# Gated linear attention with layer norms and a routed mixture of experts

A Trainium2 kernel in raw Bass, and a series of changes to it. Each change is traced through the code, then its result is given.

The kernel runs gated linear attention, a layer norm, top-4 routing over 16 experts with two shared expert chunks, and a second layer norm, for eight batches of 512 tokens. The five engines have separate instruction streams and are ordered only by counted semaphores. In the attention loop the tensor engine projects into PSUM banks, the scalar engine takes exponentials, gates and high halves, the vector engine makes the low halves, residual sums and routing steps, and GpSimd computes `rstd` and scatters token rows to `expert_in`. Pairs of 128-token tiles then pass through the experts in a ring of four buffers, and GpSimd gathers the rows of `expert_out` for `combine`, which adds them into `x_all`. The vector engine adds the shared experts with `add_shared`, takes statistics with `bn_stats`, and the scalar engine normalizes and stores the result.

## The inputs

The reference program's inputs, by name, type and shape:

~~~text
L0_attn_x: float32 [8, 512, 256]
L0_attn_Wq: float32 [256, 256]
L0_attn_bq: float32 [256]
L0_attn_Wk: float32 [256, 256]
L0_attn_bk: float32 [256]
L0_attn_Wv: float32 [256, 256]
L0_attn_bv: float32 [256]
L0_attn_Wg: float32 [256, 256]
L0_attn_bg: float32 [256]
L0_attn_Wo: float32 [256, 256]
L0_attn_bo: float32 [256]
L0_ffn_gate_w: float32 [16, 256]
L0_ffn_w1: float32 [16, 256, 128]
L0_ffn_w2: float32 [16, 128, 256]
L0_ffn_w3: float32 [16, 256, 128]
L0_ffn_ws1: float32 [256, 256]
L0_ffn_ws2: float32 [256, 256]
L0_ffn_ws3: float32 [256, 256]
~~~

## The kernel

This version passes the check below. Parts that the changes do not touch are left out, as marked.

~~~python
from contextlib import ExitStack
import concourse.bass as bass
from concourse import mybir
F32 = mybir.dt.float32
HI = mybir.dt.float16
LO = mybir.dt.bfloat16
U32 = mybir.dt.uint32
I32 = mybir.dt.int32
ALU = mybir.AluOpType
ACT = mybir.ActivationFunctionType
AX_X = mybir.AxisListType.X
P = 128
LN_EPS = 1e-5
HDIM = 16
GROUPS = 4
TOP_GROUPS = 2
TOP_K = 4
TAKEN = -1.0
FILLER = -2.0
GATING_STEPS = 16
GATE_SCALE = 64.0
SLOT_STEPS = 3
RANK_AT = 256
LIST_AT = 320
SUM_FROM = 3
GATHER_FROM = 21
GATHER_HEAD = 12
def attention_and_experts(nc: bass.Bass, x, Wq, bq, Wk, bk, Wv, bv, Wg, bg, Wo, bo,
                          gate_w, w1, w2, w3, ws1, ws2, ws3, plan_consts, out):
    NB, S, D = x.shape
    KC = D // P
    TT = S // P
    E, _, INTER = w1.shape
    SHARED = ws1.shape[1] // INTER
    NCH = SHARED + E
    PAIRS = NCH // 2
    NT = NB * TT
    PAIR = 2 * P
    MOST = NB * S // PAIR
    REGION = (MOST + 1) * PAIR
    SLOTS = PAIR + E * REGION
    NPAIR = NT * TOP_K // 2 + E
    CANDS = E * MOST // P
    RING = 4
    EARLY = NB - 1
    GROUPS_OF_PAIRS = NPAIR // RING
    FILLED = 16 * (1 + E)
    assert (P, KC, TT, E, INTER, SHARED) == (128, 2, 4, 16, 128, 2) and NPAIR == RING * GROUPS_OF_PAIRS
    assert NB == 8 and PAIRS == 9 and S == 512 and CANDS == 2 and GROUPS_OF_PAIRS == 2 * (NB + 2)
    def pairs_until(k):
        return TOP_K * P // PAIR * (k + 1) + E - 1
    W13 = 2 * KC * INTER
    WCOLS = W13 + D
    EG = E // GROUPS
    xs_dram = nc.dram_tensor("expert_in", (SLOTS, D), F32, kind="Internal").ap()
    ys_dram = nc.dram_tensor("expert_out", (NPAIR * PAIR, D), F32, kind="Internal").ap()
    with ExitStack() as ctx:
        def sb(name, shape, dt=F32):
            return ctx.enter_context(nc.sbuf_tensor(name, shape, dt))
        def bank(name):
            return ctx.enter_context(nc.psum_tensor(name, [P, 512], F32))
        def sem(name):
            return ctx.enter_context(nc.semaphore(name))
# ... lines 64 to 231 left out
        def late(i, n):
            return not isinstance(i, int) or i >= n
        block = ctx.enter_context(nc.Block())
        @block.sync
        def _(sp):
            def load_x(b):
                sp.dma_start(x_in[:, :, :], x[b].rearrange("(p t) d -> p t d", p=P)).then_inc(x_loaded, 16)
# ... lines 239 to 246 left out
            for k, w in enumerate((Wk, Wv, Wq, Wg)):
                sp.dma_start(wa_stage[:, :, k * D:(k + 1) * D],
                             w.rearrange("(c p) n -> p c n", p=P)).then_inc(wkv_loaded if k < 2 else wqg_loaded, 16)
            sp.dma_start(b_kv[:, D:], bv.partition_broadcast(P)).then_inc(small_loaded, 16)
            sp.dma_start(b_o[:, :], bo.partition_broadcast(P)).then_inc(small_loaded, 16)
            sp.dma_start(wo_sb[:, :, :], Wo.rearrange("(c p) n -> p c n", p=P)).then_inc(small_loaded, 16)
            sp.dma_start(gw_sb[:, :], gate_w).then_inc(small_loaded, 16)
            sp.dma_start(plan_sb[:, :], plan_consts).then_inc(small_loaded, 16)
            load_stage(0)
            def rows_of(dram, row):
                return dram[bass.ds(row, PAIR), :].rearrange("(p t) d -> p t d", p=P)
            def fill_end(i):
                row = sp.value_load(fill_row[0:1, i, :], min_val=0, max_val=SLOTS - PAIR)
                sp.dma_start(rows_of(xs_dram, row), end_zeros).then_inc(zero_filled, 16)
            def next_x(b):
                sp.wait_ge(x_biased, b)
                load_x(b)
            def next_stage(m):
                sp.wait_ge(we_lo_ready, m)
                load_stage(m)
# ... lines 267 to 287 left out
            for b in range(NB):
                sp.wait_ge(dispatched[b], 16 * TT * TOP_K)
            sp.wait_ge(zero_filled, FILLED)
            sp.wait_ge(kv_summed, NB)
# ... lines 292 to 300 left out
        def _(pool):
            pool.memset(ident[:, :], 0.0).then_inc(const_step, 1)
            pool.memset(head_mask[:, :, :], 0.5).then_inc(const_step, 1)
            pool.memset(earlier[:, :, :, :], 1.0).then_inc(const_step, 1)
# ... lines 305 to 321 left out
            pool.wait_ge(const_ready, 6)
            pool.wait_ge(small_loaded, 16 * 7)
            def rstd_of(ln):
                pool.wait_ge(mv_ready, ln + 1)
                if ln > NB:
                    pool.wait_ge(out_ready, ln - NB)
                pool.tensor_scalar(neg_mean[:, :], mv[:, :, 0], -1.0, None, ALU.mult)
                pool.tensor_tensor(var_eps[:, :], mv[:, :, 1], eps[:, :], ALU.add).then_inc(rstd_step, 1)
                pool.wait_ge(rstd_step, 2 * ln + 1)
                pool.tensor_tensor(rstd[:, :], var_eps[:, :], minus_half[:, :], ALU.pow).then_inc(rstd_step, 1)
                pool.wait_ge(rstd_step, 2 * ln + 2)
                pool.tensor_tensor(shift[:, :], neg_mean[:, :], rstd[:, :], ALU.mult).then_inc(rstd_ready, 1)
            def dispatch(some):
                for k, j in some:
                    b, t = k // TT, k % TT
                    if t == 0 and j == 0:
                        pool.wait_ge(slots_ready, b + 1)
                        pool.wait_ge(x1_ready, b + 1)
                    pool.indirect_dma_start(xs_dram, bass.IndirectOffsetOnAxis(ap=slots[:, b, t, j:j + 1], axis=0),
                                            x_all[:, b, t, :], None).then_inc(dispatched[b], 16)
            def product_done(step):
                if step % 2 == 0 or step < 4:
                    pool.wait_ge(h_ready, step // 2 + 1)
                else:
                    pool.wait_ge(ys_ready, step // 2 - 1)
            def gather(k):
                i = k % RING
                b, t = k // TT, k % TT
                for r in range(RING):
                    pool.wait_ge(ys_stored[r], 16 * ((pairs_until(k) - r + RING - 1) // RING))
                if k >= RING:
                    pool.wait_ge(combined, TOP_K * (k - RING + 1))
                for j in range(TOP_K):
                    n = TOP_K * k + j
                    if n == GATHER_HEAD + TT * TOP_K * b and 0 < b:
                        rstd_of(NB + b - 1)
                    step = 2 * GATHER_FROM + n
                    if step < 2 * NPAIR:
                        product_done(step)
                    pool.indirect_dma_start(y_got[i][:, j, :], None, ys_dram[0:pairs_until(k) * PAIR, :],
                                            bass.IndirectOffsetOnAxis(ap=result_of[:, b, t, j:j + 1], axis=0)
                                            ).then_inc(y_gathered[i], 16)
            rows = [(k, j) for k in range(NT) for j in range(TOP_K)]
            for b in range(3):
                rstd_of(b)
            sent = 0
            def send_after(done, count, n=1):
                nonlocal sent
                pool.wait_ge(done, count)
                dispatch(rows[sent:sent + n])
                sent += n
            for b in range(3, NB):
# ... lines 374 to 376 left out
                if b > 3:
                    rstd_of(b - 1)
                else:
                    send_after(wo_projected, 2 * b)
                send_after(kv_projected, TT * b + 4)
# ... lines 382 to 393 left out
                send_after(attended, KC * b + 2)
            for g in range(SHARED * EARLY):
                send_after(h1_ready, g + 1, 2)
                if g == 1:
                    rstd_of(NB - 1)
                else:
                    send_after(h3_ready, g + 1, 2)
                if g >= 4 and g % 2 == 1:
                    send_after(down_done, (g - 3) // 2, 1)
            dispatch(rows[sent:])
            pool.wait_ge(attended, KC * NB)
            pool.wait_ge(gated_ready, KC * NB)
            pool.wait_ge(zero_filled, FILLED)
            pool.wait_ge(results_ready, 1)
            for k in range(NT):
                gather(k)
            rstd_of(2 * NB - 1)
        @block.scalar
        def _(act):
            act.dma_start(b_kv[0:1, 0:D], bk.partition_broadcast(1)).then_inc(bk_loaded, 16)
            act.dma_start(b_q[:, :], bq.rearrange("(c p) -> p c", p=P), allow_slow_non_contiguous=True).then_inc(small_loaded, 16)
            act.dma_start(b_g[:, :], bg.rearrange("(c p) -> p c", p=P), allow_slow_non_contiguous=True).then_inc(small_loaded, 16)
            def xt_hi(b):
                for c in range(KC):
                    act.wait_ge(x_transposed, KC * b + c + 1)
                    act.activation(xT_hi[:, c, b, :], t_bank[c][:, :], ACT.Copy).then_inc(xt_hi_ready, 1)
            def x1t_hi(b):
                for c in range(KC):
                    act.wait_ge(x1_transposed, KC * b + c + 1)
                    act.activation(xT_hi[:, c, b, :], t_bank[c][:, :], ACT.Copy).then_inc(x1t_hi_ready, 1)
            def normalize_x1(b):
                act.wait_ge(rstd_ready, b + 1)
                for t in range(TT):
                    last = act.activation(x_all[:, b, t, :], x_all[:, b, t, :], ACT.Identity, bias=shift[:, t:t + 1],
                                          scale=rstd[:, t:t + 1])
                last.then_inc(x1_ready, 1)
            def split_hi(m):
                act.wait_ge(stage_loaded, 16 * 6 * (m + 1))
                act.activation(we_hi[:, 2 * m, :], stage[:, 0, :], ACT.Copy)
                act.activation(we_hi[:, 2 * m + 1, :], stage[:, 1, :], ACT.Copy).then_inc(we_hi_ready, 1)
            def routing_exp(b):
                act.wait_ge(gating_step, GATING_STEPS * b + 3)
                act.activation(r_exp[:, :, :], r_sub[:, :, :], ACT.Exp, scale=1.0 / GATE_SCALE).then_inc(r_exp_ready, 1)
            def take_kv(b, t, prev):
                act.wait_ge(kv_projected, TT * b + t + 1)
                if prev:
                    act.wait_ge(kv_summed, b)
                values = kv[:, t, D:].rearrange("p (c n) -> p c n", c=KC)[:, :, 0:P]
                act.activation(kv[:, t, 0:D], kv_bank[t % 2][:, 0:D], ACT.Relu)
                act.activation(k_exp[:, t, :], kv_bank[t % 2][:, 0:D], ACT.Exp)
                act.activation(values, kv_bank[t % 2][:, D:].rearrange("p (c n) -> p c n", c=KC), ACT.Copy).then_inc(kv_taken, 1)
            def batch(b, prev, prev2, nxt, early=None, mid=None):
                take_kv(b, 0, prev)
                take_kv(b, 1, prev)
                if prev2:
                    routing_exp(b - 2)
                if early is not None:
                    split_hi(early)
                take_kv(b, 2, prev)
                take_kv(b, 3, prev)
                if nxt:
                    xt_hi(b + 1)
                if prev:
                    normalize_x1(b - 1)
                def q_parts(c):
                    act.wait_ge(q_projected, KC * b + c + 1)
                    if prev:
                        act.wait_ge(attended, KC * b)
                    elif c == 0:
                        act.wait_ge(gw_transposed, 1)
                        act.activation(gwT_hi, y_bank[0][:, 0:KC * E].rearrange("p (c e) -> p c e", c=KC),
                                       ACT.Copy, scale=GATE_SCALE).then_inc(gw_hi_ready, 1)
                    act.activation(q_fm[:, c, :], qg_bank[c][:, :], ACT.Relu, bias=b_q[:, c:c + 1])
                    if prev:
                        act.wait_ge(q_ready, KC * b)
                    act.activation(q_exp[:, c, :], qg_bank[c][:, :], ACT.Exp, bias=b_q[:, c:c + 1]).then_inc(q_exp_ready, 1)
                q_parts(0)
                q_parts(1)
                if prev:
                    x1t_hi(b - 1)
                if mid is not None:
                    split_hi(mid)
                for c in range(KC):
                    act.wait_ge(g_projected, KC * b + c + 1)
                    if prev:
                        act.wait_ge(gated_ready, KC * b)
                    else:
                        act.wait_ge(bias_heads_ready, 1)
                    act.activation(gate[:, c, :], qg_bank[c][:, :], ACT.Tanh, bias=half_b_g[:, c:c + 1], scale=0.5).then_inc(gate_ready, 1)
            xt_hi(0)
            act.wait_ge(wkv_loaded, 16 * 2)
            act.activation(wa_hi[:, :, 0:2 * D], wa_stage[:, :, 0:2 * D], ACT.Copy).then_inc(wa_hi_ready, 1)
            act.wait_ge(bk_loaded, 16)
            act.activation(bk_hi[:, :], b_kv[0:1, 0:D], ACT.Copy).then_inc(bk_hi_ready, 1)
            act.wait_ge(wqg_loaded, 16 * 2)
            act.activation(wa_hi[:, :, 2 * D:], wa_stage[:, :, 2 * D:], ACT.Copy).then_inc(wa_hi_ready, 1)
            act.wait_ge(small_loaded, 16 * 7)
            act.activation(half_b_g[:, :], b_g[:, :], ACT.Copy, scale=0.5).then_inc(b_g_halved, 1)
            act.wait_ge(b_g_halved, 1)
            batch(0, False, False, True, early=0)
            batch(1, True, False, True, mid=1)
            with act.Fori(2, 5) as b:
                batch(b, True, True, True, early=2 * b - 2, mid=2 * b - 1)
            batch(5, True, True, True, early=2 * 5 - 2)
            batch(6, True, True, True)
            batch(NB - 1, True, True, False)
            routing_exp(NB - 2)
            act.wait_ge(x_biased, NB)
            def shared(g):
                act.wait_ge(h1_ready, g + 1)
                if g > 0:
                    act.wait_ge(a_ready, g)
                act.activation(s_act, h_banks[g % 2][0][:, :], ACT.Silu).then_inc(silu_ready, 1)
                act.wait_ge(a_ready, g + 1)
                if g >= 2 * SHARED:
                    act.wait_ge(down_done, g // SHARED - 1)
                act.activation(a_hi[g % 4][:, :], a_act, ACT.Copy).then_inc(a_hi_ready, 1)
# ... lines 511 to 514 left out
            shared(2)
            routing_exp(NB - 1)
            for g in range(3, SHARED * EARLY):
                shared(g)
            def xst_hi(g, r):
# ... lines 520 to 524 left out
            def ys_copy(g, r, group):
                act.wait_ge(ys_ready, g + 1)
                if late(group, 1):
                    act.wait_ge(ys_stored[r], 16 * group)
                act.activation(ys[r][:, :, :], y_bank[r % 2][:, :].rearrange("p (t d) -> p t d", t=2),
                               ACT.Copy).then_inc(ys_copied, 1)
            def ys_store(g, r):
                act.wait_ge(ys_copied, g + 1)
                act.dma_start(ys_dram.rearrange("(g p t) d -> g p t d", t=2, p=P)[g],
                              ys[r][:, :, :]).then_inc(ys_stored[r], 16)
            def final_norm(b, t):
                if t == 0:
                    act.wait_ge(rstd_ready, NB + b + 1)
                    if late(b, 1):
                        act.wait_ge(out_stored, 16 * b)
                last = act.activation(o_sb[:, t, :], x_all[:, b, t, :], ACT.Identity, bias=shift[:, t:t + 1],
                                      scale=rstd[:, t:t + 1])
                if t == TT - 1:
                    last.then_inc(out_ready, 1)
            def store_out(b):
                act.wait_ge(out_ready, b + 1)
                act.dma_start(out[b].rearrange("(p t) d -> p t d", p=P), o_sb[:, :, :]).then_inc(out_stored, 16)
# ... lines 547 to 563 left out
            def two_groups(q, norm=None, store=None, last=False):
                for i in range(2 * RING):
                    pair(RING * q + i, i % RING, q + i // RING, not (last and i >= 2 * RING - 2))
                    if store is not None and i == 1:
                        store_out(store)
                    if norm is not None and i >= RING:
                        final_norm(norm, i - RING)
# ... lines 571 to 586 left out
            store_out(b)
            for g in range(SHARED * EARLY, SHARED * NB):
                shared(g)
            for n in range(b + 1, NB):
# ... lines 591 to 594 left out
        def _(dve):
# ... lines 596 to 603 left out
                    dve.tensor_tensor(xT_lo[:, c, b, :], t_bank[c][:, :], xT_hi[:, c, b, :],
                                      ALU.subtract).then_inc(x1t_lo_ready, 1)
            def apply_gate(b, has_prev):
                for c in range(KC):
                    dve.wait_ge(attended, KC * b + c + 1)
                    dve.wait_ge(gate_ready, KC * b + c + 1)
                    if has_prev:
                        dve.wait_ge(wo_projected, 2 * b)
                    dve.scalar_tensor_tensor(gated[:, c, :], gate[:, c, :], 1.0, y_bank[c][:, :], ALU.add, ALU.mult).then_inc(gated_ready, 1)
            def norm_stats(rows, ln):
                for t in range(TT):
                    last = dve.bn_stats(bn[:, t, :], rows(t))
                last.then_inc(bn_ready, 1)
                norm_moments(ln)
            def norm_moments(ln):
                dve.wait_ge(bn_ready, ln + 1)
                dve.memset(wait_pad[:, :], 0.0)
                for t in range(TT):
                    last = dve.bn_aggr(mv[:, t, :], bn[:, t, :])
                last.then_inc(mv_ready, 1)
            def x_plus_bias(b):
                dve.wait_ge(x_transposed, KC * (b + 1))
                dve.tensor_tensor(x_all[:, b, :, :], x_in[:, :, :],
                                  b_o[:, :].unsqueeze(1).to_broadcast([P, TT, D]), ALU.add).then_inc(x_biased, 1)
            def split_lo(m):
                dve.wait_ge(we_hi_ready, m + 1)
                dve.tensor_tensor(we_lo[:, 2 * m:2 * m + 2, :], stage[:, :, :], we_hi[:, 2 * m:2 * m + 2, :],
                                  ALU.subtract).then_inc(we_lo_ready, 1)
            def residual(b, has_prev):
                dve.wait_ge(x_biased, b + 1)
                if has_prev:
                    dve.wait_ge(x1_ready, b)
                for h in range(2):
                    dve.wait_ge(wo_projected, 2 * b + h + 1)
                    dve.tensor_tensor(x_all[:, b, 2 * h:2 * h + 2, :],
                                      y_bank[h][:, :].rearrange("p (t d) -> p t d", t=2),
                                      x_all[:, b, 2 * h:2 * h + 2, :], ALU.add).then_inc(residual_ready, 1)
                dve.wait_ge(residual_ready, 2 * b + 2)
                norm_stats(lambda t: x_all[:, b, t, :], b)
            def routing_head(b):
                at = GATING_STEPS * b
                parts = t_bank[1][:, 0:2 * TT * E].rearrange("p (t k e) -> p t e k", t=TT, k=2)
                per_tile = [P, TT, E]
                dve.wait_ge(logits_ready, b + 1)
                dve.tensor_reduce(logits[:, :, :], parts, AX_X, ALU.add).then_inc(gating_step, 1)
                dve.wait_ge(gating_step, at + 1)
                dve.tensor_reduce(r_max[:, :], logits[:, :, :], AX_X, ALU.max).then_inc(gating_step, 1)
                dve.wait_ge(gating_step, at + 2)
                dve.tensor_tensor(r_sub[:, :, :], logits[:, :, :], r_max[:, :].unsqueeze(2).to_broadcast(per_tile),
                                  ALU.subtract).then_inc(gating_step, 1)
            def routing_tail(b):
# ... lines 655 to 689 left out
                dve.wait_ge(gating_step, at + 14)
                dve.memset(top8[:, :, TOP_K:], FILLER).then_inc(gating_step, 1)
                dve.wait_ge(gating_step, at + 15)
                dve.memset(wait_pad[:, :], 0.0)
# ... lines 694 to 700 left out
            def assign_slots(b):
# ... lines 702 to 716 left out
                dve.wait_ge(slots_step, at + 3)
                dve.tensor_scalar(slots[:, b, :, :], slot8[:, b, :, 0:TOP_K], 1.0, None, ALU.subtract).then_inc(slots_ready, 1)
            def plan_pairs(part):
                if part == 0:
# ... lines 721 to 753 left out
            def of_tiles(first_batch):
                return slot_of[:, first_batch:, :, :].rearrange("p b t e -> p (b t) e")
            def place_results(part):
                every = [P, NT, E]
                index = work[:, 0:NT * E].rearrange("p (t e) -> p t e", e=E)
                def reached(j):
                    first = TT * (j // 2)
                    return work[:, (1 + j % 2) * NT * E:(2 + j % 2) * NT * E].rearrange("p (t e) -> p t e", e=E)[:, first:, :]
                def add_reached(j):
                    dve.tensor_tensor(of_tiles(j // 2), of_tiles(j // 2), reached(j), ALU.add).then_inc(place_step, 1)
# ... lines 764 to 774 left out
                if 2 <= part < 2 + MOST:
                    j = part - 2
                    dve.wait_ge(place_step, 3 if j < 2 else 2 * j + 1)
                    dst = of_tiles(0) if j == 0 else reached(j)
                    width = [P, NT - TT * (j // 2), E]
# ... lines 780 to 801 left out
            def weigh_slots(i, part):
# ... lines 803 to 817 left out
                if part == 2:
                    dve.wait_ge(weight_step, at + 2)
                    dve.tensor_reduce(c_of_slot[:, rows, :], match, AX_X, ALU.add).then_inc(c_of_slot_ready, 1)
            def batch(b, prev, prev2, nxt, early=None, late_split=None):
                if prev:
                    apply_gate(b - 1, prev2)
                if prev2:
                    routing_tail(b - 2)
                if prev:
                    residual(b - 1, prev2)
                if nxt:
                    xt_lo(b + 1)
                    x_plus_bias(b + 1)
                dve.wait_ge(kv_taken, TT * (b + 1))
                dve.scalar_tensor_tensor(kv[:, :, 0:D], k_exp[:, :, :], 1.0, kv[:, :, 0:D],
                                         ALU.min, ALU.add).then_inc(k_ready, 1)
                if early is not None:
                    split_lo(early)
                for c in range(KC):
                    dve.wait_ge(q_exp_ready, KC * b + c + 1)
                    dve.scalar_tensor_tensor(q_fm[:, c, :], q_exp[:, c, :], 1.0, q_fm[:, c, :],
                                             ALU.min, ALU.add).then_inc(q_ready, 1)
                if prev:
                    x1t_lo(b - 1)
                if not prev:
                    dve.wait_ge(gw_hi_ready, 1)
                    dve.scalar_tensor_tensor(gwT_lo, y_bank[0][:, 0:KC * E].rearrange("p (c e) -> p c e", c=KC), GATE_SCALE,
                                             gwT_hi, ALU.mult, ALU.subtract).then_inc(gw_lo_ready, 1)
                dve.wait_ge(kv_summed, b + 1)
                if prev:
                    dve.wait_ge(attended, KC * b)
                sums = kv_bank[0][:, :].rearrange("p (c n) -> p c n", c=KC)
                dve.tensor_tensor(kv_heads[:, :, :], sums[:, :, 0:P], head_mask[:, :, :], ALU.mult).then_inc(kv_masked, 1)
                dve.wait_ge(kv_masked, b + 1)
                for c in range(KC):
                    last = dve.scalar_tensor_tensor(kv_heads[:, c, :], bias_heads[:, c, :], sums[:, c, P:P + 1],
                                                    kv_heads[:, c, :], ALU.mult, ALU.add)
                last.then_inc(kv_heads_ready, 1)
                if prev:
                    routing_head(b - 1)
                if prev2:
                    assign_slots(b - 2)
                if late_split is not None:
                    split_lo(late_split)
# ... lines 862 to 865 left out
            def weights_lo(k):
                half = slice(2 * D * k, 2 * D * (k + 1))
                dve.wait_ge(wa_hi_ready, k + 1)
                dve.tensor_tensor(wa_lo[:, :, half], wa_stage[:, :, half], wa_hi[:, :, half],
                                  ALU.subtract).then_inc(wa_lo_ready, 1)
            weights_lo(0)
            dve.wait_ge(bk_hi_ready, 1)
            dve.tensor_tensor(bk_lo[:, :], b_kv[0:1, 0:D], bk_hi[:, :], ALU.subtract).then_inc(bk_lo_ready, 1)
            weights_lo(1)
            dve.wait_ge(small_loaded, 16 * 7)
            x_plus_bias(0)
            dve.wait_ge(const_ready, 6)
            dve.tensor_tensor(bias_heads[:, :, :], head_mask[:, :, :], b_kv[:, D:].rearrange("p (c n) -> p c n", c=KC),
                              ALU.mult).then_inc(bias_heads_ready, 1)
            def count_consts():
                dve.wait_ge(wa_lo_ready, 2)
                dve.memset(wa_flat[:, 0:2 * D], 0.0).then_inc(zeros_ready, 1)
                dve.tensor_copy(before[:, :], before_f).then_inc(count_consts_ready, 1)
                dve.tensor_copy(next_slot[:, 0, :], region_start).then_inc(prefixed, 1)
                dve.tensor_copy(cand_hi[:, :], cand_number).then_inc(count_consts_ready, 1)
                dve.memset(begun[:, :, 0:1], 0.0)
            batch(0, False, False, True, early=0)
# ... lines 888 to 895 left out
            def shared_hidden(g):
                dve.wait_ge(silu_ready, g + 1)
                dve.wait_ge(h3_ready, g + 1)
                if g > 0:
                    dve.wait_ge(a_lo_ready, g)
                dve.tensor_tensor(a_act, h_banks[g % 2][1][:, :], s_act, ALU.mult).then_inc(a_ready, 1)
                dve.wait_ge(a_hi_ready, g + 1)
                dve.tensor_tensor(a_lo[g % 4][:, :], a_act, a_hi[g % 4][:, :], ALU.subtract).then_inc(a_lo_ready, 1)
            def add_shared(n):
                dve.wait_ge(dispatched[n], 16 * TT * TOP_K)
                dve.wait_ge(down_done, n + 1)
                for h in range(2):
                    last = dve.tensor_tensor(x_all[:, n, 2 * h:2 * h + 2, :],
                                             y_bank[h][:, :].rearrange("p (t d) -> p t d", t=2),
                                             x_all[:, n, 2 * h:2 * h + 2, :], ALU.add)
                last.then_inc(shared_added, 1)
# ... lines 912 to 934 left out
            placed = 0
            for n in range(4, EARLY):
                for g in range(SHARED * n, SHARED * (n + 1)):
                    shared_hidden(g)
# ... lines 939 to 941 left out
                add_shared(n - 1)
            add_shared(EARLY - 1)
            dve.wait_ge(shared_added, EARLY)
            def xst_lo(g, r):
                dve.wait_ge(xst_hi_ready, g + 1)
                dve.tensor_tensor(xsT_lo[r][:, :, :], t_bank[r % 2][:, :].rearrange("p (c n) -> p c n", c=KC),
                                  xsT_hi[r][:, :, :], ALU.subtract).then_inc(xst_lo_ready, 1)
            def pair(g, r, ahead=True, add=(), parts=()):
# ... lines 950 to 954 left out
                dve.tensor_tensor(a_pair, h_banks[r % 2][0][:, 2 * P:], s_pair, ALU.mult).then_inc(pair_a_ready, 1)
                if add:
                    combine(*add[0])
                for part in parts:
                    part[0](*part[1:])
                dve.wait_ge(at_hi_ready, g + 1)
                dve.tensor_tensor(aT_lo[r % 2][:, :], a_pair, aT_hi[r % 2][:, :], ALU.subtract).then_inc(at_lo_ready, 1)
                if add:
                    combine(*add[1])
            def combine(b, t, j):
                if j == 0:
                    dve.wait_ge(y_gathered[t], 16 * TOP_K * (b + 1))
                if late(b, 1) or t > 0 or j > 0:
                    dve.wait_ge(combined, TOP_K * (TT * b + t) + j)
                weight = c_of_slot[:, TT * b + t, j:j + 1]
                dve.scalar_tensor_tensor(x_all[:, b, t, :], y_got[t][:, j, :], weight, x_all[:, b, t, :],
                                         ALU.mult, ALU.add).then_inc(combined, 1)
                if j == TOP_K - 1:
                    dve.wait_ge(combined, TOP_K * (TT * b + t + 1))
                    dve.memset(wait_pad[:, :], 0.0)
                    last = dve.bn_stats(bn[:, t, :], x_all[:, b, t, :])
                    if t == TT - 1:
                        last.then_inc(bn_ready, 1)
                        if late(b, 1):
                            dve.wait_ge(rstd_ready, NB + b)
                        norm_moments(NB + b)
            def two_groups(q, b=None, parts=(), last=False):
                for i in range(2 * RING):
                    add = [(b, i // 2, 2 * (i % 2) + j) for j in range(2)] if b is not None else ()
                    pair(RING * q + i, i % RING, not (last and i >= 2 * RING - 2), add,
                         parts[i] if i < len(parts) else ())
            places = [[(place_results, k)] for k in range(placed, 8 + MOST)]
            weighs = [(weigh_slots, i, k) for i in range(NB // 2) for k in range(3)]
# ... lines 988 to 991 left out
                two_groups(2 * i, parts=parts[8 * i:8 * i + 8])
            dve.wait_ge(c_of_slot_ready, NB // 2)
            two_groups(2 * SUM_FROM, 0)
            with dve.Fori(1, NPAIR // 8 - SUM_FROM - 1) as b:
                two_groups(2 * (SUM_FROM + b), b)
            summed = NPAIR // 8 - SUM_FROM
            two_groups(GROUPS_OF_PAIRS - 2, summed - 1, last=True)
            for g in range(SHARED * EARLY, SHARED * NB):
                shared_hidden(g)
            add_shared(EARLY)
            dve.wait_ge(shared_added, NB)
            for b in range(summed, NB):
                for t in range(TT):
                    for j in range(TOP_K):
                        combine(b, t, j)
        @block.tensor
        def _(pe):
            def product(dst, sta_hi, sta_lo, mov_hi, mov_lo, start, stop):
                pe.matmul(dst, sta_hi, mov_hi, start=start, stop=False)
                pe.matmul(dst, sta_hi, mov_lo, start=False, stop=False)
                return pe.matmul(dst, sta_lo, mov_hi, start=False, stop=stop)
            def transpose_x(src, done):
                for c in range(KC):
                    for t in range(TT):
                        last = pe.transpose(t_bank[c][:, t * P:(t + 1) * P], src[:, t, c * P:(c + 1) * P],
                                            ident[:, :])
                    last.then_inc(done, 1)
            def project_kv(b, t):
                if not (isinstance(b, int) and b == 0) or t >= 2:
                    pe.wait_ge(kv_taken, TT * b + t - 1)
                if not (isinstance(b, int) and b == 0) and t == 0:
                    pe.wait_ge(kv_heads_ready, b)
                tok = slice(t * P, (t + 1) * P)
                for c in range(KC):
                    if c == KC - 1:
                        pe.matmul(kv_bank[t % 2][:, 0:D], ones[0:1, :], bk_hi[:, :], start=False, stop=False)
                        pe.matmul(kv_bank[t % 2][:, 0:D], ones[0:1, :], bk_lo[:, :], start=False, stop=False)
                    last = product(kv_bank[t % 2][:, :], xT_hi[:, c, b, tok], xT_lo[:, c, b, tok],
                                   wa_hi[:, c, 0:2 * D], wa_lo[:, c, 0:2 * D], c == 0, c == KC - 1)
                last.then_inc(kv_projected, 1)
# ... lines 1032 to 1037 left out
            def project_out(b):
                for h in range(2):
                    pe.wait_ge(gated_ready, KC * (b + 1))
                    for t in range(2 * h, 2 * h + 2):
                        for c in range(KC):
                            last = pe.matmul(y_bank[h][:, (t % 2) * D:(t % 2 + 1) * D],
                                             gated[:, c, t * P:(t + 1) * P], wo_sb[:, c, :],
                                             start=c == 0, stop=c == KC - 1)
                    last.then_inc(wo_projected, 1)
# ... lines 1047 to 1053 left out
            def attend(b):
                pe.wait_ge(kv_heads_ready, b + 1)
                pe.wait_ge(q_ready, KC * (b + 1))
                for c in range(KC):
                    pe.matmul(y_bank[c][:, :], kv_heads[:, c, :], q_fm[:, c, :], start=True,
                              stop=True).then_inc(attended, 1)
            def route(b):
                for t in range(TT):
                    dst = t_bank[1][:, 2 * t * E:2 * (t + 1) * E]
                    for c in range(KC):
                        hi, lo = xT_hi[:, c, b, t * P:(t + 1) * P], xT_lo[:, c, b, t * P:(t + 1) * P]
                        pe.matmul(dst, hi, gwT_both[:, c, :], start=c == 0, stop=False)
                        last = pe.matmul(dst, lo, gwT_both[:, c, :], start=False, stop=c == KC - 1)
                last.then_inc(logits_ready, 1)
            def count_tokens(b):
                pe.wait_ge(c_ready, b + 1)
                counts = t_bank[1][:, 2 * TT * E:4 * TT * E].rearrange("p (t e) -> p t e", e=E)
                chosen = sel_all[:, b, :, :]
                pe.matmul(counts[:, 0:TT, :], before[:, :], chosen, start=True, stop=False)
                for u in range(TT - 1):
                    pe.matmul(counts[:, u + 1:TT, :], ones[:, :],
                              chosen[:, u:u + 1, :].to_broadcast([P, TT - 1 - u, E]), start=False, stop=u == TT - 2)
                for u in range(TT):
                    last = pe.matmul(counts[:, TT + u:, :], ones[:, :],
                                     chosen[:, u:u + 1, :].to_broadcast([P, TT - u, E]), start=u == 0, stop=u == TT - 1)
                last.then_inc(counted, 1)
# ... lines 1080 to 1088 left out
                for k in range(CANDS):
                    pe.matmul(t_bank[1][0:1, LIST_AT:LIST_AT + NPAIR], cand_hi[:, CANDS:], cand_at[:, k, :],
                              start=k == 0, stop=k == CANDS - 1)
                for k in range(CANDS):
                    pe.matmul(t_bank[1][0:1, LIST_AT + NPAIR:LIST_AT + 2 * NPAIR], cand_hi[:, k:k + 1], cand_at[:, k, :],
                              start=k == 0, stop=k == CANDS - 1)
                for k in range(CANDS):
                    last = pe.matmul(t_bank[0][:, k * P:(k + 1) * P], ones[:, :], pos_diag[:, k, :], start=True, stop=True)
                last.then_inc(listed, 1)
            def transpose_gates():
                pe.wait_ge(small_loaded, 16 * 7)
                for c in range(KC):
                    last = pe.transpose(y_bank[0][:, c * E:(c + 1) * E], gw_sb[:, c * P:(c + 1) * P], ident[0:E, 0:E])
                last.then_inc(gw_transposed, 1)
            def batch(b, prev, prev2, nxt):
                pe.wait_ge(xt_lo_ready, KC * (b + 1))
                project_kv(b, 0)
                project_kv(b, 1)
                if prev:
                    project_out(b - 1)
                project_kv(b, 2)
                project_kv(b, 3)
                if not prev:
                    transpose_gates()
                    pe.wait_ge(wa_lo_ready, 2)
                if nxt:
                    pe.wait_ge(x_loaded, 16 * (b + 2))
                if prev2:
                    pe.wait_ge(x1t_lo_ready, KC * (b - 1))
                    pe.wait_ge(gating_step, GATING_STEPS * (b - 2) + 1)
                    pe.wait_ge(prefixed, b - 1)
                if nxt:
                    transpose_x(x_in, x_transposed)
                if prev:
                    pe.wait_ge(gate_ready, KC * b)
                project_features(b, 0, 2 * D, q_projected)
                project_features(b, 1, 2 * D, q_projected)
                if nxt:
                    pe.wait_ge(xt_lo_ready, KC * (b + 2))
                if prev:
                    pe.wait_ge(x1_ready, b)
                    transpose_x(x_all[:, b - 1, :, :], x1_transposed)
                pe.wait_ge(q_exp_ready, KC * b + 1)
                project_features(b, 0, 3 * D, g_projected)
                sum_kv(b)
                pe.wait_ge(q_exp_ready, KC * b + 2)
                project_features(b, 1, 3 * D, g_projected)
                if prev:
                    pe.wait_ge(x1t_lo_ready, KC * b)
                    if prev2:
                        if isinstance(b, int) and b == 2:
                            pe.wait_ge(count_consts_ready, 2)
                        count_tokens(b - 2)
                    route(b - 1)
                    pe.wait_ge(residual_ready, 2 * b)
                else:
                    pe.wait_ge(gw_lo_ready, 1)
                attend(b)
            pe.wait_ge(const_ready, 6)
            pe.wait_ge(x_loaded, 16)
            transpose_x(x_in, x_transposed)
            pe.wait_ge(wa_lo_ready, 1)
            pe.wait_ge(bk_lo_ready, 1)
            pe.wait_ge(v_ones_ready, 1)
            batch(0, False, False, True)
            batch(1, True, False, True)
            for b in range(2, 5):
                batch(b, True, True, True)
            batch(5, True, True, True)
            batch(6, True, True, True)
            batch(NB - 1, True, True, False)
            def up(g, n, par):
                if late(g, 2):
                    pe.wait_ge(a_ready, g - 1)
# ... lines 1163 to 1168 left out
            def down(n):
# ... lines 1170 to 1173 left out
                for t in range(TT):
                    tok = slice(t * P, (t + 1) * P)
                    for j in range(SHARED):
                        last = product(y_bank[t // 2][:, (t % 2) * D:(t % 2 + 1) * D], a_hi[at + j][:, tok], a_lo[at + j][:, tok],
                                       we_hi[:, j, W13:], we_lo[:, j, W13:], j == 0, j == SHARED - 1)
                last.then_inc(down_done, 1)
# ... lines 1180 to 1190 left out
            pe.wait_ge(prefixed, NB - 1)
            transpose_x(x_all[:, NB - 1, :, :], x1_transposed)
            up(3, 1, 1)
            pe.wait_ge(x1t_lo_ready, KC * NB)
            count_tokens(NB - 2)
            route(NB - 1)
            pe.wait_ge(residual_ready, 2 * NB)
            down(0)
            up(4, 2, 0)
# ... lines 1200 to 1220 left out
            def chunk_of(g):
                return pe.value_load(pair_chunk[0:1, g, :], min_val=SHARED, max_val=NCH - 1)
# ... lines 1223 to 1245 left out
            def two_groups(q, last=False):
                chunks = [chunk_of(RING * q)]
                for i in range(2 * RING):
                    g, r = RING * q + i, i % RING
                    pe.wait_ge(xst_lo_ready, g + 1)
                    if not (last and i >= 2 * RING - 2):
                        transpose_xs(g + 2, (r + 2) % RING, q + 1 + (i + 2) // RING)
                    up_pair(g, r, chunks[i])
                    if i < 2 * RING - 1:
                        chunks.append(chunk_of(g + 1))
                    if i >= 2:
                        down_pair(g - 2, (r - 2) % RING, chunks[i - 2])
                    elif late(q, 1):
                        down_pair(g - 2, (r - 2) % RING, chunk_of(g - 2))
                return chunks[-2:]
# ... lines 1261 to 1263 left out
            transpose_xs(1, 1, 1)
            pe.wait_ge(a_ready, SHARED * EARLY)
            pe.wait_ge(shared_added, EARLY)
            two_groups(0)
            with pe.Fori(1, GROUPS_OF_PAIRS // 2 - 1) as q2:
# ... lines 1269 to 1282 left out
_INS = ["L0_attn_x", "L0_attn_Wq", "L0_attn_bq", "L0_attn_Wk", "L0_attn_bk", "L0_attn_Wv", "L0_attn_bv",
# ... lines 1284 to 1299 left out
def kernel(**inputs):
# ... lines 1301 to 1308 left out
    for name in _INS + ["plan_consts"]:
        a = _np.ascontiguousarray(sources[name])
        arrays[f"in_{name}"] = a
        args.append(nc.dram_tensor(f"in_{name}", a.shape, mybir.dt.from_np(a.dtype), kind="ExternalInput").ap())
    shape = arrays["in_L0_attn_x"].shape
    args.append(nc.dram_tensor("out_0", shape, F32, kind="ExternalOutput").ap())
# ... lines 1315 to 1318 left out
~~~

## The check

Each version is built for the chip and then run in the instruction-level simulator with its race detector on. The run must end, and the outputs must be finite and agree with the reference within bounds. A version can fail by a data race (a PSUM bank conflict among them), a semaphore race, a deadlock, NaN or inf, wrong values, a read of memory that it has not written, or a refusal by the build. The simulator fills memory that was never written with NaN and refuses most reads of bytes that still belong to an earlier tile.

## Change 1, to the kernel above

~~~diff
--- before.py
+++ after.py
@@ -1141,15 +1141,19 @@
                         count_tokens(b - 2)
                     route(b - 1)
                     pe.wait_ge(residual_ready, 2 * b)
-                else:
-                    pe.wait_ge(gw_lo_ready, 1)
                 attend(b)
             pe.wait_ge(const_ready, 6)
             pe.wait_ge(x_loaded, 16)
             transpose_x(x_in, x_transposed)
-            pe.wait_ge(wa_lo_ready, 1)
+            pe.wait_ge(small_loaded, 16 * 8)
+            for c in range(KC):
+                last = pe.transpose(y_bank[0][:, c * E:(c + 1) * E], gw_sb[:, c * P:(c + 1) * P], ident[0:E, 0:E])
+            last.then_inc(gw_transposed, 1)
+            pe.wait_ge(wa_lo_ready, 2)
+            pe.wait_ge(gw_lo_ready, 1)
             pe.wait_ge(bk_lo_ready, 1)
             pe.wait_ge(v_ones_ready, 1)
+            pe.wait_ge(count_consts_ready, 3)
             batch(0, False, False, True)
             batch(1, True, False, True)
             for b in range(2, 5):
~~~

The tensor engine transposes gw_sb into y_bank[0] before batch(0), keeps transpose_gates inside that batch, and moves the gw_lo_ready wait ahead of it beside new or raised waits. Two things are to be checked: whether the increments of small_loaded and count_consts_ready add up to the counts waited for, and whether gw_lo_ready can reach 1 before the tensor engine issues any instruction of batch(0).

The printed increments of `small_loaded` are five on the sync engine (`bv`, `bo`, `Wo`, `gate_w`, `plan_consts`) and two on the scalar engine (`bq`, `bg`), 16 each, which makes 112. Every other printed reader waits for that `16 * 7`; the new wait asks for 128. `count_consts` raises `count_consts_ready` by 2, and the new wait asks for 3. The 128 stands first of the new waits in the tensor engine's stream, so that engine parks there, ahead of `batch(0)`.

The wait for `gw_lo_ready` is a second fault, met only behind the first, and it closes a circle by itself. Its increment is in the vector engine's `batch(0)`, behind `dve.wait_ge(kv_taken, TT * (b + 1))`, which needs 4. Those four come from the scalar engine's `take_kv`, which begins with `act.wait_ge(kv_projected, TT * b + t + 1)`, here 1. `kv_projected` is raised by `project_kv(b, 0)` inside the tensor engine's `batch(0)`. It stays 0, so scalar, vector and tensor engine wait without end.

Verdict: it deadlocks.

Result: the version deadlocked.

~~~text
DeadlockException: Deadlock detected!
simulate(): machine quiescent with 45 timeline(s) still parked — deadlock:
  core 0 I-1804: parked on SemWait { wait: SyncWait { sync_type: semaphore, id: 146, ant_name: Some("kv_projected"), wait_mode: sem_ge_imm, wait_value: Some(1), wait_reg: None }, receive_overhead_ns: 8 }
  core 0 I-1805: parked on DeviceAcquire { device: Engine { engine: Activation, component: WAIT_STAGE }, role: OTHER, parts: DeviceParts { mask: 65535, mode: 0 } }
  core 0 I-1806: parked on DeviceAcquire { device: Engine { engine: Activation, component: WAIT_STAGE }, role: OTHER, parts: DeviceParts { mask: 65535, mode: 0 } }
  core 0 I-1808: parked on DeviceAcquire { device: Engine { engine: Activation, component: WAIT_STAGE }, role: OTHER, parts: DeviceParts { mask: 65535, mode: 0 } }
[cut]
~~~

## Change 2, to the kernel above

~~~diff
--- before.py
+++ after.py
@@ -445,8 +445,6 @@
             def batch(b, prev, prev2, nxt, early=None, mid=None):
                 take_kv(b, 0, prev)
                 take_kv(b, 1, prev)
-                if prev2:
-                    routing_exp(b - 2)
                 if early is not None:
                     split_hi(early)
                 take_kv(b, 2, prev)
@@ -480,6 +478,8 @@
                     else:
                         act.wait_ge(bias_heads_ready, 1)
                     act.activation(gate[:, c, :], qg_bank[c][:, :], ACT.Tanh, bias=half_b_g[:, c:c + 1], scale=0.5).then_inc(gate_ready, 1)
+                if prev:
+                    routing_exp(b - 1)
             xt_hi(0)
             act.wait_ge(wkv_loaded, 16 * 2)
             act.activation(wa_hi[:, :, 0:2 * D], wa_stage[:, :, 0:2 * D], ACT.Copy).then_inc(wa_hi_ready, 1)
@@ -497,7 +497,6 @@
             batch(5, True, True, True, early=2 * 5 - 2)
             batch(6, True, True, True)
             batch(NB - 1, True, True, False)
-            routing_exp(NB - 2)
             act.wait_ge(x_biased, NB)
             def shared(g):
                 act.wait_ge(h1_ready, g + 1)
@@ -610,11 +609,6 @@
                     if has_prev:
                         dve.wait_ge(wo_projected, 2 * b)
                     dve.scalar_tensor_tensor(gated[:, c, :], gate[:, c, :], 1.0, y_bank[c][:, :], ALU.add, ALU.mult).then_inc(gated_ready, 1)
-            def norm_stats(rows, ln):
-                for t in range(TT):
-                    last = dve.bn_stats(bn[:, t, :], rows(t))
-                last.then_inc(bn_ready, 1)
-                norm_moments(ln)
             def norm_moments(ln):
                 dve.wait_ge(bn_ready, ln + 1)
                 dve.memset(wait_pad[:, :], 0.0)
@@ -638,8 +632,11 @@
                     dve.tensor_tensor(x_all[:, b, 2 * h:2 * h + 2, :],
                                       y_bank[h][:, :].rearrange("p (t d) -> p t d", t=2),
                                       x_all[:, b, 2 * h:2 * h + 2, :], ALU.add).then_inc(residual_ready, 1)
-                dve.wait_ge(residual_ready, 2 * b + 2)
-                norm_stats(lambda t: x_all[:, b, t, :], b)
+                    dve.wait_ge(residual_ready, 2 * b + h + 1)
+                    for t in range(2 * h, 2 * h + 2):
+                        last = dve.bn_stats(bn[:, t, :], x_all[:, b, t, :])
+                last.then_inc(bn_ready, 1)
+                norm_moments(b)
             def routing_head(b):
                 at = GATING_STEPS * b
                 parts = t_bank[1][:, 0:2 * TT * E].rearrange("p (t k e) -> p t e k", t=TT, k=2)
@@ -961,7 +958,7 @@
                 dve.tensor_tensor(aT_lo[r % 2][:, :], a_pair, aT_hi[r % 2][:, :], ALU.subtract).then_inc(at_lo_ready, 1)
                 if add:
                     combine(*add[1])
-            def combine(b, t, j):
+            def combine(b, t, j, stats=True):
                 if j == 0:
                     dve.wait_ge(y_gathered[t], 16 * TOP_K * (b + 1))
                 if late(b, 1) or t > 0 or j > 0:
@@ -969,7 +966,7 @@
                 weight = c_of_slot[:, TT * b + t, j:j + 1]
                 dve.scalar_tensor_tensor(x_all[:, b, t, :], y_got[t][:, j, :], weight, x_all[:, b, t, :],
                                          ALU.mult, ALU.add).then_inc(combined, 1)
-                if j == TOP_K - 1:
+                if j == TOP_K - 1 and stats:
                     dve.wait_ge(combined, TOP_K * (TT * b + t + 1))
                     dve.memset(wait_pad[:, :], 0.0)
                     last = dve.bn_stats(bn[:, t, :], x_all[:, b, t, :])
~~~

The scalar engine runs routing_exp(b - 1) at the end of batch b, residual takes bn_stats after each half, and combine gains a stats flag. Two things are to be checked: whether gating_step reaches the count in routing_exp(b - 1) without needing later scalar work, with r_exp free by then, and whether each bn_stats in residual reads only x_all rows whose add has completed.

`routing_exp(b - 1)` waits for `GATING_STEPS * (b - 1) + 3`. The last three counts are the three increments of `routing_head(b - 1)`, the third being the write of `r_sub`, in the vector engine's own batch b. That head needs `route(b - 1)`, which the tensor engine issues after the gate projections and `x1t_lo_ready`. The scalar work behind these, `q_parts`, `normalize_x1` and `x1t_hi`, precedes the new call, so no later scalar instruction is needed. The lower 16 * (b - 1) counts are all steps of batches 0 to b - 2, and `routing_tail(b - 2)` is issued ahead of the head, so `r_exp` is free. Calls 0 to 6 now fall in batches 1 to 7, and call 7 stays after `shared(2)`.

In `residual` the add of half h raises `residual_ready` to 2 * b + h + 1, and the new wait asks for that count. The two `bn_stats` after it read tiles 2 * h and 2 * h + 1, the rows that add wrote. Tile 3 alone increments `bn_ready`, once per batch, for `norm_moments(b)`.

Verdict: it passes the check.

Result: the version passed the check.

## Change 3, on top of change 2

~~~diff
--- before.py
+++ after.py
@@ -995,12 +995,16 @@
             two_groups(GROUPS_OF_PAIRS - 2, summed - 1, last=True)
             for g in range(SHARED * EARLY, SHARED * NB):
                 shared_hidden(g)
+            for t in range(2):
+                for j in range(TOP_K):
+                    combine(EARLY, t, j, stats=False)
             add_shared(EARLY)
             dve.wait_ge(shared_added, NB)
-            for b in range(summed, NB):
-                for t in range(TT):
-                    for j in range(TOP_K):
-                        combine(b, t, j)
+            for t in range(2):
+                dve.bn_stats(bn[:, t, :], x_all[:, EARLY, t, :])
+            for t in range(2, TT):
+                for j in range(TOP_K):
+                    combine(EARLY, t, j)
         @block.tensor
         def _(pe):
             def product(dst, sta_hi, sta_lo, mov_hi, mov_lo, start, stop):
~~~

The vector engine combines tiles 0 and 1 of batch EARLY before add_shared(EARLY) and takes their bn_stats afterwards, leaving tiles 2 and 3 in the old order. Two things are to be checked: whether every combine write to x_all has completed before add_shared(EARLY) reads those rows, and whether bn holds final statistics of all four tiles when bn_ready is incremented.

`summed` is 80 // 8 - 3 = 7, which is `EARLY`, and batches 0 to 6 have brought `combined` to 7 * 16 = 112. Each `combine` waits for `TOP_K * (TT * b + t) + j` and then updates `x_all[:, b, t, :]`, so each is ordered behind the one before it. The eighth early call, t = 1 and j = 3, waits for 119, and its own completion makes 120. With `stats=False` the branch that waits for 120 is skipped. `add_shared(EARLY)` follows with waits for `dispatched[n]` and for `down_done` at 8, and that combine raises neither.

The first add there reads `x_all[:, n, 2 * h:2 * h + 2, :]` with h = 0, tiles 0 and 1. The Trainium skill, page "VectorE: DVE Perf Modes", says that the drain between vector instructions does not make a read after a write safe without a semaphore.

For `bn`, tiles 0 and 1 follow `shared_added` at 8 and tile 3 increments `bn_ready`, which is in order. The read of tile 1 in `add_shared` is unordered against the eighth write, a data race on `x_all`.

Verdict: it fails with a data race.

Result: the version failed with a data race.

~~~text
RaceCondition: Single-core race (core 0)
READ(x_all) without proper synchronization with prior op WRITE(x_all) which is DVE instruction #1092, but this READ is only synchronized with DVE instructions through #1091.
Prior Instruction I-4975 : DVE TensorScalarPtr wait:S[combined]>=119 out=[dt.float32@x_all_set+7424:[[8192, 128], [1, 256]]] in=[dt.float32@gate_set+768:[[1024, 128], [1, 256]], dt.float32@c_of_slot_set+119:[[128, 128], [1, 1]], dt.float32@x_all_set+7424:[[8192, 128], [1, 256]]] op0=AluOpType.mult reverse0=False op1=AluOpType.add reverse1=False apply_transpose=False is_tensor_scalar_addr=False is_scalar_tensor_tensor=True is_tensor_tensor_scan=False negate_second_output=False  update:S[combined]++1
[cut]
~~~

## Change 4, on top of change 2

~~~diff
--- before.py
+++ after.py
@@ -353,7 +353,7 @@
                     pool.wait_ge(combined, TOP_K * (k - RING + 1))
                 for j in range(TOP_K):
                     n = TOP_K * k + j
-                    if n == GATHER_HEAD + TT * TOP_K * b and 0 < b:
+                    if n == GATHER_HEAD + TT * TOP_K * b and 0 < b < NB - 1:
                         rstd_of(NB + b - 1)
                     step = 2 * GATHER_FROM + n
                     if step < 2 * NPAIR:
@@ -407,6 +407,7 @@
             pool.wait_ge(results_ready, 1)
             for k in range(NT):
                 gather(k)
+            rstd_of(2 * NB - 2)
             rstd_of(2 * NB - 1)
         @block.scalar
         def _(act):
@@ -995,12 +996,16 @@
             two_groups(GROUPS_OF_PAIRS - 2, summed - 1, last=True)
             for g in range(SHARED * EARLY, SHARED * NB):
                 shared_hidden(g)
+            for t in range(TT - 1):
+                for j in range(TOP_K):
+                    combine(EARLY, t, j, stats=False)
+            dve.wait_ge(combined, TOP_K * (TT * EARLY + TT - 1))
             add_shared(EARLY)
             dve.wait_ge(shared_added, NB)
-            for b in range(summed, NB):
-                for t in range(TT):
-                    for j in range(TOP_K):
-                        combine(b, t, j)
+            for t in range(TT - 1):
+                dve.bn_stats(bn[:, t, :], x_all[:, EARLY, t, :])
+            for j in range(TOP_K):
+                combine(EARLY, TT - 1, j)
         @block.tensor
         def _(pe):
             def product(dst, sta_hi, sta_lo, mov_hi, mov_lo, start, stop):
~~~

Three tiles of batch EARLY are combined before add_shared(EARLY), their bn_stats follow it, and rstd_of(2 * NB - 2) moves behind the last gather. Two things are to be checked: whether every gather can finish without rstd_ready having counted rstd_of(2 * NB - 2), and whether the added wait on combined covers the last early combine before add_shared(EARLY) reads x_all.

`rstd_of(2 * NB - 2)` is norm 14, that of batch 6. A gather waits for stored pairs, for product steps and for `combined` at `TOP_K * (k - RING + 1)`, whose largest value is 112, at k = 31. Batches 0 to 6 supply 7 * 16 = 112. The last of these calls, t = 3 and j = 3 of batch 6, increments `combined` before its `dve.wait_ge(rstd_ready, NB + b)`, and that wait asks for 14, ending with norm 13. Norm 13 is still issued inside the gathers, at n = 12 + 96 = 108 in `gather(27)`, which needs `combined` at only 96. Gathers 28 to 31 therefore finish without norm 14. It follows them and brings `rstd_ready` to 15, the count for which `combine(EARLY, TT - 1, j)` waits at its end.

The twelve early combines raise `combined` from 112 to 124. The added wait asks for 4 * (28 + 3) = 124, which only the last one's completion reaches, so `add_shared(EARLY)` reads finished rows. Statistics of tiles 0 to 2 follow `shared_added` at 8, and tile 3 follows at `combined` 128 with the `bn_ready` increment.

Verdict: it passes the check.

Result: the version passed the check.

## Change 5, on top of change 2

~~~diff
--- before.py
+++ after.py
@@ -995,12 +995,17 @@
             two_groups(GROUPS_OF_PAIRS - 2, summed - 1, last=True)
             for g in range(SHARED * EARLY, SHARED * NB):
                 shared_hidden(g)
+            for t in range(2):
+                for j in range(TOP_K):
+                    combine(EARLY, t, j, stats=False)
+            dve.wait_ge(combined, TOP_K * (TT * EARLY + 2))
             add_shared(EARLY)
             dve.wait_ge(shared_added, NB)
-            for b in range(summed, NB):
-                for t in range(TT):
-                    for j in range(TOP_K):
-                        combine(b, t, j)
+            for t in range(2):
+                dve.bn_stats(bn[:, t, :], x_all[:, EARLY, t, :])
+            for t in range(2, TT):
+                for j in range(TOP_K):
+                    combine(EARLY, t, j)
         @block.tensor
         def _(pe):
             def product(dst, sta_hi, sta_lo, mov_hi, mov_lo, start, stop):
~~~

Tiles 0 and 1 of batch EARLY are combined before add_shared(EARLY), with a wait on combined between, and their bn_stats are taken after shared_added. Two things are to be checked: whether the count TOP_K * (TT * EARLY + 2) covers the last early combine into x_all, and whether bn holds statistics of the final x_all rows for all four tiles when bn_ready is incremented.

`summed` is 80 // 8 - 3 = 7, equal to `EARLY`, so the removed loop handled batch 7 alone and `combined` stands at 112 when batches 0 to 6 are done. Eight early combines raise it to 120. The last, t = 1 and j = 3, waits for 119 and adds one when its write to `x_all` completes. The wait asks for 4 * (28 + 2) = 120, so it passes only after that write, and both adds of `add_shared(EARLY)` are issued behind it.

`shared_added` reaches `NB` = 8 when the second of those adds completes. The two `bn_stats` of tiles 0 and 1 follow that wait, and these rows get no further addend. Tiles 2 and 3 then run `combine` with its default `stats`: each takes four addends, waits for `combined` at 124 and 128, and only then runs its `bn_stats`. Tile 3 alone increments `bn_ready`. The Trainium skill, page "PSUM — Partial Sum Buffer", calls the vector queue strict FIFO, so all four writes of `bn` are issued before `norm_moments(15)`, whose `bn_aggr` waits for `bn_ready` at 16.

Verdict: it passes the check.

Result: the version passed the check.
